# A change to a kernel

A Trainium2 kernel in raw Bass. Each change is traced through the code before it is run; then its result is given, and at the end why.

## The inputs

The reference program's inputs, by name, type and shape:

~~~text
L0_attn_x: float32 [4, 512, 128]
L0_attn_norm_w: float32 [128]
L0_attn_Wq: float32 [128, 128]
L0_attn_Wk: float32 [128, 128]
L0_attn_Wv: float32 [128, 128]
L0_attn_Wbeta: float32 [8, 128]
L0_attn_bbeta: float32 [8]
L0_attn_Wig: float32 [8, 128]
L0_attn_big: float32 [8]
L0_attn_Wog: float32 [8, 128]
L0_attn_bog: float32 [8]
L0_attn_Wout: float32 [128, 128]
L0_attn_bout: float32 [128]
L0_ffn_weight: float32 [128, 128]
L0_ffn_aux_weight1: float32 [128, 128]
L0_ffn_aux_weight2: float32 [128, 128]
L0_ffn_bias: float32 [128]
L1_attn_weight: float32 [2048, 128]
L1_ffn_router_w: float32 [128, 8]
L1_ffn_router_b: float32 [8]
L1_ffn_w1: float32 [8, 128, 512]
L1_ffn_b1: float32 [8, 512]
L1_ffn_w2: float32 [8, 512, 128]
L1_ffn_b2: float32 [8, 128]
L1_ffn_game_emb: float32 [8, 128]
L2_attn_w_qkv: float32 [128, 384]
L2_attn_wo: float32 [128, 128]
L2_attn_lambda_q1: float32 [8]
L2_attn_lambda_q2: float32 [8]
L2_attn_lambda_k1: float32 [8]
L2_attn_lambda_k2: float32 [8]
L2_attn_norm_w: float32 [16, 8]
L2_ffn_router_w: float32 [8, 128]
L2_ffn_w1: float32 [8, 128, 512]
L2_ffn_w2: float32 [8, 512, 128]
L3_attn_Wq: float32 [128, 128]
L3_attn_Wk: float32 [128, 128]
L3_attn_Wv: float32 [128, 128]
L3_attn_norm_w: float32 [8, 16]
L3_attn_Wo: float32 [128, 128]
L3_attn_bo: float32 [128]
L3_attn_diff_weight: float32 []
L3_ffn_gate_w: float32 [128, 8]
L3_ffn_w1: float32 [8, 128, 64]
L3_ffn_w2: float32 [8, 64, 128]
L3_ffn_w3: float32 [8, 128, 64]
~~~

## The kernel

This version passes the check below. Parts that the changes do not touch are left out, as marked.

~~~python
from contextlib import ExitStack
import numpy as np
import concourse.bass as bass
from concourse import mybir
F32 = mybir.dt.float32
I32 = mybir.dt.int32
U32 = mybir.dt.uint32
BF16 = mybir.dt.bfloat16
ALU = mybir.AluOpType
ACT = mybir.ActivationFunctionType
AX = mybir.AxisListType.X
P = 128
B, L, C = 4, 512, 128
NT = B * L // P
TB = L // P
LN_EPS = 1e-5
E = 8
HI = 512
IT = HI // P
# ... lines 20 to 28 left out
        self.sem = ctx.enter_context(nc.semaphore(name))
        self.start = 0
    def at(self, n):
        return n + self.start
# ... lines 33 to 35 left out
    def passed(self, n):
        self.start += n
class Chain:
    def __init__(self, eng, signal, base=0):
        self.eng, self.counted, self.base, self.n = eng, signal, base, 0
    def link(self, ins):
        self.n += 1
        ins.then_inc(self.counted.sem, 1)
        self.eng.wait_ge(self.counted.sem, self.counted.at(self.base + self.n))
def constants():
    r = np.arange(P)
    c = {"ident": np.eye(P, dtype=np.float32)}
# ... lines 48 to 96 left out
class Kernel:
    def __init__(self, nc, ctx, a, out):
# ... lines 99 to 102 left out
        sb = self.sb
        self.X = sb("X", [P, NT, C])
        self.N = sb("N", [P, NT, C])
        self.nT = sb("nT", [P, NT * P])
        self.ident = sb("ident", [P, P])
# ... lines 108 to 111 left out
        self.psum = ctx.enter_context(nc.psum_tensor("psum", [P, 8, 512], F32))
        self.banks = [self.psum[:, i, :] for i in range(8)]
# ... lines 114 to 127 left out
        self.f3d = sb("f3d", [P, IT, P])
        self.f3sel = sb("f3sel", [3 * E, IT * P])
        self.f3asked = self.f3kept = False
        self.CENTRE = sb("CENTRE", [P, P])
        self.ahead = {n: self.semaphore_of(f"ahead_{n}") for n in "turned columns".split()}
        self.ahead["scored"] = self.semaphore_of("route_scored")
        names = "fresh stats moments variance root shift rows rows_act turned ready".split()
        self.norm = {n: self.semaphore_of(f"norm_{n}") for n in names}
    def sb(self, name, shape, dt=F32, ctx=None):
        return (ctx or self.ctx).enter_context(self.nc.sbuf_tensor(name, shape, dt))
# ... lines 138 to 144 left out
    def semaphore_of(self, name):
        if name not in self.named:
            self.named[name] = Signal(self.nc, self.ctx, name)
        return self.named[name]
    def load(self):
# ... lines 150 to 153 left out
        with nc.Block() as block:
            @block.sync
            def _(sp):
                for b in range(B):
                    sp.dma_start(self.X[:, b * TB:(b + 1) * TB, :], a["x"][:, b * TB:(b + 1) * TB, :]
                                 ).then_inc(loaded[b].sem, 16)
                sp.dma_start(self.ident[:], a["ident"]).then_inc(consts.sem, 16)
# ... lines 161 to 181 left out
            def _(dve):
# ... lines 183 to 186 left out
                dve.tensor_copy(self.identb[:], self.ident[:])
                dve.tensor_scalar(self.CENTRE[:], self.ident[:], -1.0 / C, None, ALU.add).then_inc(centre.sem, 1)
# ... lines 189 to 197 left out
    def store_batch(self, sp, b):
        t = slice(b * TB, (b + 1) * TB)
        sp.dma_start(self.out[:, t, :], self.X[:, t, :]).then_inc(self.semaphore_of("stored").sem, 16)
    def store(self):
        stored = self.semaphore_of("stored")
        with self.nc.Block() as block:
            @block.sync
            def _(sp):
                sp.dma_start(self.out, self.X[:]).then_inc(stored.sem, 16)
                sp.wait_ge(stored.sem, 16)
    def moments(self, dve, b):
        S = self.norm
        for t in range(b * TB, (b + 1) * TB):
            last = dve.bn_stats(self.stats[:, t, :], self.X[:, t, :])
# ... lines 212 to 215 left out
        S = self.norm
# ... lines 217 to 221 left out
        S = self.norm
# ... lines 223 to 228 left out
    def parts_of(self, kind):
        if kind not in self.parts:
            self.parts[kind] = self.nc.dram_tensor(f"parts{kind}", (2, B, 8, P, L), BF16).ap()
# ... lines 232 to 244 left out
    def score_ahead(self, pe, done=None):
        if not self.routes:
            return
        S, banks = self.ahead, self.banks
# ... lines 249 to 254 left out
        for b in range(B):
# ... lines 256 to 259 left out
            for j in range(TB):
                last = pe.transpose(banks[b % 2][:, j * P:(j + 1) * P], self.X[:, b * TB + j, :], self.ident[:])
            last.then_inc(S["turned"].sem, 1)
# ... lines 263 to 265 left out
    def take_ahead(self, act, b):
        if not self.routes:
            return
        S = self.ahead
        act.wait_ge(S["turned"].sem, S["turned"].at(b + 1))
        act.activation(self.nT[:, b * L:(b + 1) * L], self.banks[b % 2], ACT.Copy).then_inc(S["columns"].sem, 1)
    def ahead_passed(self):
        if self.routes:
            self.ahead["turned"].passed(B)
            self.ahead["columns"].passed(B)
    def norm_scale(self, dve):
        S, rs = self.norm, self.rs
# ... lines 278 to 282 left out
    def norm_all_rows(self, act):
        S, rs = self.norm, self.rs
        self.norm_root(act)
        act.wait_ge(S["shift"].sem, S["shift"].at(1))
        for b in range(B):
            for t in range(b * TB, (b + 1) * TB):
                last = act.activation(self.N[:, t, :], self.X[:, t, :], ACT.Identity, bias=rs[:, 3, t:t + 1],
# ... lines 290 to 292 left out
        S = self.norm
# ... lines 294 to 296 left out
    def norm_rows(self, dve):
        S, rs = self.norm, self.rs
# ... lines 299 to 301 left out
        for b in range(B):
            for t in range(b * TB, (b + 1) * TB - (1 if b else 0)):
                ins = dve.tensor_scalar(self.N[:, t, :], self.X[:, t, :], self.mv[:, t, 0:1], rs[:, 2, t:t + 1],
                                        ALU.subtract, ALU.mult)
            ins.then_inc(S["rows"].sem, 1)
# ... lines 307 to 311 left out
    def norm_last_row(self, act, b):
        S, rs = self.norm, self.rs
        act.wait_ge(S["shift"].sem, S["shift"].at(1))
        t = (b + 1) * TB - 1
        act.activation(self.N[:, t, :], self.X[:, t, :], ACT.Identity, bias=rs[:, 3, t:t + 1], scale=rs[:, 2, t:t + 1]
                       ).then_inc(S["rows_act"].sem, 1)
    def norm_take(self, act, b):
        S = self.norm
        act.wait_ge(S["turned"].sem, S["turned"].at(b + 1))
# ... lines 321 to 327 left out
    def norm_turn(self, pe, b):
        S = self.norm
        self.norm_rows_done(pe, b)
        for j in range(TB):
            last = pe.transpose(self.banks[b][:, j * P:(j + 1) * P], self.N[:, b * TB + j, :], self.ident[:])
        last.then_inc(S["turned"].sem, 1)
    def norm_rows_done(self, eng, b):
        S = self.norm
# ... lines 336 to 340 left out
    def norm_passed(self):
        S = self.norm
        for n in ("variance", "root", "shift"):
            S[n].passed(1)
        for n in ("rows", "turned", "ready"):
            S[n].passed(B)
        S["rows_act"].passed(B - 1)
    def ffn0(self):
# ... lines 349 to 368 left out
        w, banks, X = self.f0w, self.banks, self.X
        fresh = self.norm["fresh"]
        with nc.Block() as block:
# ... lines 372 to 396 left out
            def _(dve):
# ... lines 398 to 408 left out
                for b in range(B):
                    dve.wait_ge(tanhed.sem, tanhed.at(b + 1))
                    s = slice(b * TB, (b + 1) * TB)
                    dve.scalar_tensor_tensor(out=X[:, s, :], in0=y[:, s, :], scalar=0.5, in1=X[:, s, :],
# ... lines 413 to 449 left out
    def gla(self):
        nc, a, X, nT, banks, psum = self.nc, self.a, self.X, self.nT, self.banks, self.psum
        stage = ExitStack()
        def sb(name, shape, dt=F32):
            return self.sb(f"g_{name}", shape, dt, stage)
# ... lines 455 to 478 left out
        HS = sb("HS", [P, 2, P])
# ... lines 480 to 500 left out
        S = {n: self.semaphore_of(f"gla_{n}") for n in names + loop_names}
        with nc.Block() as block:
# ... lines 503 to 521 left out
            def _(pe):
# ... lines 523 to 539 left out
                pe.matmul(banks[4][:, 0:P], LO[:], self.ident[:], start=False, stop=True).then_inc(S["sums"].sem, 1)
            @block.scalar
            def _(act):
# ... lines 543 to 547 left out
                act.activation(Z[:, 3], Z[:, 3], ACT.Ln, bias=1.0).then_inc(S["exps"].sem, 1)
# ... lines 549 to 556 left out
            def _(dve):
# ... lines 558 to 562 left out
                dve.tensor_tensor(X[:], X[:], BO[:].unsqueeze(1).broadcast_to([P, NT, C]), ALU.add)
# ... lines 564 to 609 left out
        def per_head(ap, it, w):
            return ap[:, bass.ds(it.tile, 1)].rearrange("p o h -> p (o h)").unsqueeze(2).broadcast_to([P, NH0, w])
        end = Item(TB - 1, B - 1)
        with nc.Block() as block:
# ... lines 614 to 620 left out
            def _(pool):
                def stage_tile(it):
                    need(pool, "proj", it, -1)
                    pool.tensor_copy(HS[:, it.p, :], nT[:, bass.ds(it.column, P)]).then_inc(S["tile"].sem, 1)
# ... lines 625 to 643 left out
            def _(pe):
                def project(it):
                    need(pe, "tile", it, 1)
                    need(pe, "vv", it, 0)
                    pe.matmul(banks[0][:, 0:W3], HS[:, it.p, :], WA[:, 0:W3], start=True, stop=True
# ... lines 649 to 657 left out
                def sums_of(it):
                    return CT[:, bass.ds(it.tile, 1), :].rearrange("r o t -> r (o t)")
                def turn(it):
                    need(pe, "rot", it, 1)
                    need(pe, "eft", it, 0)
                    for s in range(2):
                        pe.transpose(banks[3][:, s * P:(s + 1) * P], QK[:, it.b, s * P:(s + 1) * P], self.ident[:])
                    pe.matmul(banks[3][:, 2 * P:3 * P], SEL[:], sums_of(it), start=True, stop=True
                              ).then_inc(S["qkT"].sem, 1)
# ... lines 667 to 696 left out
                def step(c, b, first, last):
                    old, now, nxt, new = (Item(c, b, off, first, last) for off in (-1, 0, 1, 2))
                    sim(now)
                    if nxt.real:
                        turn(nxt)
# ... lines 702 to 712 left out
                turn(Item(0, 0))
# ... lines 714 to 718 left out
            def _(act):
                act.preload_act_table(ACT.Exp)
                def decay(it):
                    need(act, "expo", it, 1)
                    need(act, "attn", it, -3)
                    for h in range(NH0):
                        last = act.activation(D[:, it.b, h * P:(h + 1) * P], banks[1 + h // 4][:, h % 4 * P:(h % 4 + 1) * P],
                                              ACT.Exp, bias=NCUM[:, bass.ds(it.tile, 1), h].rearrange("p o -> p o"))
# ... lines 727 to 749 left out
            def _(dve):
                def early(it):
# ... lines 752 to 755 left out
                    angles = bass.ds(it.angles, 2 * C)
# ... lines 757 to 778 left out
                def state(it):
                    need(dve, "masked", it, 1)
                    dve.scalar_tensor_tensor(out=M[:, it.b, :], in0=M[:, it.b, :], scalar=MD[:, bass.ds(it.tile, 1)],
                                             in1=UM[:], op0=ALU.mult, op1=ALU.add).then_inc(S["state"].sem, 1)
                def residual(it):
                    need(dve, "outp", it, 1)
                    xt = X[:, bass.ds(it.tile, 1)].rearrange("p o c -> p (o c)")
                    dve.tensor_tensor(xt, banks[6][:, C:2 * C], xt, ALU.add).then_inc(S["x"].sem, 1)
# ... lines 787 to 815 left out
        landed.passed(48)
    def moe(self, kind):
        nc, a, X, N, nT, rt, banks = self.nc, self.a, self.X, self.N, self.nT, self.rt, self.banks
# ... lines 819 to 825 stand in the diff
        fixed = sb("fixed", [P, FIXED[kind]])
        UPTO = sb("UPTO", [P, P])
        UPTOB = sb("UPTOB", [P, P], BF16)
# ... lines 829 to 845 left out
        EQ = sb("EQ", [P, M, R], BF16)
        RHS = sb("RHS", [P, M, 2, R], BF16)
        OHS = sb("OHS", [P, M, P], BF16)
        LOW = sb("LOW", [P, R])
        SLOT = sb("SLOT", [P, 3, R])
        ROWS = sb("ROWS", [P, 2, R], I32)
        AFTER = sb("AFTER", [P, 2, R, E])
        EID = sb("EID", [P, R])
        EIDI = sb("EIDI", [P, R], I32)
# ... lines 855 to 863 stand in the diff
        YB = [N[:]] + ([] if one else [sb("YB", [P, NT, C])[:]])
        aux = [(fixed[:], f"fixed{kind}"), (UPTO[:], "upto")]
        if one:
            b1 = sb("b1", [P, E, IT])
            b2 = sb("b2", [P, NT * P])
            game = sb("game", [P, E])
            TB1 = sb("TB1", [P, R, IT, E])
            B1 = sb("B1", [P, R, IT])
            TG = sb("TG", [P, R, E])
            GAME = sb("GAME", [P, 2, R])
            OHT = sb("OHT", [P, P])
            aux += [(b1[:], "b1"), (b2[:], "b2"), (game[:], "game")]
        small = self.semaphore_of("stage_load")
        rows_dram = self.dram("rows", ((1 + NT) * P, C))
        y_dram = self.dram(f"y{kind}", ((1 + M + R) * P, C))
# ... lines 879 to 882 left out
        names = ("chosen ranked placed spread inverted indexed experts tabled turned xt up gelu "
                 "down y chosen_t bias added mixed weighed constants").split()
        S = {n: self.semaphore_of(f"moe_{n}") for n in names}
# ... lines 886 to 893 stand in the diff
        at = 0
        const = {}
        for name, n in (("over", 16), ("tri", E * E), ("cols", P), ("tile", M), ("row", 1), ("spare", R), ("slots", R)):
            const[name] = fixed[:, at:at + n]
# ... lines 898 to 903 stand in the diff
                load(sp)
                for b in range(B):
                    sp.wait_ge(self.norm["rows"].sem, self.norm["rows"].at(b + 1))
# ... lines 907 to 910 left out
                for e in range(E):
                    sp.dma_start(DOWN[:, e, :], w[e, :, HI:2 * HI]).then_inc(resident.sem, 16)
# ... lines 913 to 915 left out
                for r in range(R):
                    e = sp.value_load(EIDI[0:1, r:r + 1], min_val=0, max_val=E - 1)
                    if r >= DEEP:
# ... lines 919 to 926 stand in the diff
                        sp.dma_start(YB[k][:, b * TB:(b + 1) * TB, :],
                                     y_dram[m * P:(m + TB) * P].rearrange("(t p) c -> p t c", p=P)
                                     ).then_inc(back[b].sem, 16)
            @block.gpsimd
            def _(pool):
                pool.memset(ONESB[:], 1.0)
                pool.memset(RESET[:, :, 1:M], 1.0)
                pool.memset(RESET[:, :, 0:1], 0.0).then_inc(S["constants"].sem, 1)
                pool.wait_ge(small.sem, small.at(16 * len(aux)))
                pool.tensor_scalar(UPTOB[:], UPTO[:], 1.0, None, ALU.subtract).then_inc(S["constants"].sem, 1)
# ... lines 937 to 949 stand in the diff
                pool.wait_ge(S["indexed"].sem, S["indexed"].at(1))
                for r in range(AHEAD):
                    gather(r)
                for r in range(R):
                    scatter(r)
                    if r + AHEAD < R:
                        gather(r + AHEAD)
# ... lines 957 to 974 stand in the diff
                def down(r, e):
                    if r == 0:
                        pe.wait_ge(resident.sem, resident.at(16 * E))
                    pe.wait_ge(S["gelu"].sem, S["gelu"].at(r + 1))
# ... lines 979 to 993 stand in the diff
                        pe.matmul(banks[bank], self.identb[:], OHS[:, 0:4, :].rearrange("p m t -> p (m t)"),
                                  start=True, stop=True)
                pe.wait_ge(S["constants"].sem, S["constants"].at(2))
# ... lines 997 to 1001 left out
                if one:
# ... lines 1003 to 1005 left out
                for m in range(M):
                    pe.wait_ge(S["spread"].sem, S["spread"].at(m + 1))
                    last = pe.matmul(banks[2][:, 0:2 * R], OHS[:, m, :], RHS[:, m].rearrange("p a r -> p (a r)"),
                                     start=(m == 0), stop=(m == M - 1))
                last.then_inc(S["inverted"].sem, 1)
                pe.wait_ge(S["experts"].sem, S["experts"].at(1))
                of = expert(0)
# ... lines 1013 to 1032 stand in the diff
                self.score_ahead(pe, fresh)
            @block.scalar
            def _(act):
                best = rt[:, 2]
                self.norm_all_rows(act)
                if not one:
# ... lines 1039 to 1041 left out
                    act.activation(best[:, :, 1], best[:, :, 0], ACT.Exp).then_inc(S["powered"].sem, 1)
                else:
                    act.wait_ge(S["chosen_t"].sem, S["chosen_t"].at(1))
                    act.activation(OHT[:], banks[7][:, 0:P], ACT.Copy).then_inc(S["chosen_t"].sem, 1)
# ... lines 1046 to 1061 stand in the diff
                    for b in range(B):
                        act.wait_ge(back[b].sem, back[b].at(32))
                        if b == 0:
                            act.wait_ge(S["weighed"].sem, S["weighed"].at(1))
# ... lines 1066 to 1075 left out
            def _(dve):
# ... lines 1077 to 1093 left out
                if one:
# ... lines 1095 to 1105 left out
                if not one:
# ... lines 1107 to 1129 left out
                ch.link(dve.tensor_tensor(EQ[:], PF[:, 0].unsqueeze(2).broadcast_to([P, M, R]),
                                          const["slots"].unsqueeze(1).broadcast_to([P, M, R]), ALU.is_equal))
                dve.tensor_tensor(RHS[:, :, 0, :], EQ[:], const["tile"].unsqueeze(2).broadcast_to([P, M, R]), ALU.mult)
# ... lines 1133 to 1138 left out
                ch.link(dve.tensor_copy(LOW[:], banks[2][:, R:2 * R]))
                ch.link(dve.scalar_tensor_tensor(out=d, in0=banks[2][:, 0:R], scalar=float(P), in1=LOW[:], op0=ALU.mult,
# ... lines 1141 to 1149 left out
                if not one:
# ... lines 1151 to 1160 left out
                if one:
# ... lines 1162 to 1166 left out
                    ch.link(dve.tensor_tensor(TB1[:], is_of.unsqueeze(2).broadcast_to([P, R, IT, E]),
                                              b1[:].rearrange("p e n -> p n e").unsqueeze(1).broadcast_to([P, R, IT, E]),
                                              ALU.mult))
                    ch.link(dve.tensor_reduce(GAME[:, 0], TG[:], AX, ALU.add))
                    ch.link(dve.tensor_scalar(GAME[:, 1], GAME[:, 0], 0.1, None, ALU.mult))
# ... lines 1172 to 1205 stand in the diff
                    t = slice(b * TB, (b + 1) * TB)
                    dve.wait_ge(back[b].sem, back[b].at(16 * K))
                    if not one:
                        ch.link(dve.tensor_tensor(YB[0][:, t, :], YB[0][:, t, :],
                                                  CW[:, 0, t].unsqueeze(2).broadcast_to([P, TB, C]), ALU.mult))
                    ins = dve.tensor_tensor(X[:, t, :], YB[0][:, t, :], X[:, t, :], ALU.add)
                    if not one:
                        ch.link(ins)
                        dve.wait_ge(S["mixed"].sem, S["mixed"].at(b + 1))
                        ins = dve.tensor_tensor(X[:, t, :], YB[1][:, t, :], X[:, t, :], ALU.add)
                    ins.then_inc(fresh.sem, 1)
# ... lines 1217 to 1229 left out
        for n in ("turned", "xt", "up", "gelu", "down", "y"):
            S[n].passed(R)
        stored.passed(16 * (B + 1))
        small.passed(16 * len(aux))
        self.norm_rows_passed()
        self.moments_passed()
        self.ahead_passed()
        fresh.passed(B)
# ... lines 1238 to 1247 stand in the diff
            back[b].passed(16 * K)
        if one:
            S["tabled"].passed(1)
            S["chosen_t"].passed(2)
            S["bias"].passed(B)
            S["added"].passed(B)
# ... lines 1254 to 1259 left out
    def ffn3(self):
        nc, X, nT, cw, rt, rs, banks = self.nc, self.X, self.nT, self.cw, self.rt, self.rs, self.banks
# ... lines 1262 to 1270 left out
        SELB = self.scratch("f3selb", [3 * E, IT * P], BF16, stage)
# ... lines 1272 to 1274 left out
        hT = self.scratch("f3hT", [P, 2, IT, L], F32, stage)
        if not kept:
            FIX = self.scratch("f3fix", [P, 2, L], BF16, stage)
        S = {n: self.semaphore_of(f"f3_{n}") for n in "cols ct parts expand z tanh h".split()}
# ... lines 1279 to 1282 left out
        U = B * IT
        BANK_OF = (0, 1, 3, 2)
        counts = {}
        with nc.Block() as block:
# ... lines 1287 to 1304 left out
            def _(pe):
                def project(u):
                    b, it = divmod(u, IT)
# ... lines 1308 to 1319 left out
                def expand(u):
                    b, it = divmod(u, IT)
                    if u < 2:
                        pe.wait_ge(S["ct"].sem, S["ct"].at(u + 1))
                    elif it == 0:
# ... lines 1325 to 1329 left out
                def down(b, t):
                    out = banks[2 + (b + 1) % 2]
                    if t == 0:
                        pe.wait_ge(S["h"].sem, S["h"].at(IT * (b + 1)))
# ... lines 1334 to 1337 left out
                    for it in range(IT):
                        last = pe.matmul(out[:, t * P:(t + 1) * P], hT[:, b % 2, it, t * P:(t + 1) * P],
                                         self.f3d[:, it, :], start=(it == 0), stop=(it == IT - 1))
# ... lines 1341 to 1355 left out
                for u in range(U):
# ... lines 1357 to 1359 left out
                    if u >= IT:
                        down(u // IT - 1, u % IT)
                for t in range(TB):
                    down(B - 1, t)
# ... lines 1364 to 1398 left out
            def _(dve):
# ... lines 1400 to 1448 left out
                def hidden(u):
                    b, it = divmod(u, IT)
# ... lines 1451 to 1455 left out
                def residual(b):
                    dve.wait_ge(S["out"].sem, S["out"].at(TB * (b + 1)))
                    x = X[:, b * TB:(b + 1) * TB, :].rearrange("p t c -> p (t c)")
# ... lines 1459 to 1465 left out
                for u in range(U):
# ... lines 1467 to 1469 left out
                    if u >= 2 * IT and u % IT == 0:
                        residual(u // IT - 2)
                    if u >= 2 * IT and u % IT == 2:
                        seen(u // IT - 2)
# ... lines 1474 to 1498 left out
    def diff_attention(self, kind):
        nc, a, X, N, nT, psum, banks = self.nc, self.a, self.X, self.N, self.nT, self.psum, self.banks
# ... lines 1501 to 1506 left out
        DV = 2 * dims
        W = DV + 1
# ... lines 1509 to 1511 left out
        GW = 4 * GROUP * W
        copies = (((0, (0, 1, 2)), (1, (3, 5)), (2, (4,))), ((0, (2, 3, 4)), (1, (1, 5)), (2, (0,))))
        stage = ExitStack()
        def sb(name, shape, dt=F32):
            return self.sb(f"{name}_{kind}", shape, dt, stage)
# ... lines 1517 to 1521 left out
        MIX = sb("MIX", [P, 4])
# ... lines 1523 to 1532 left out
        V = sb("V", [P, NT, C])
        VST = sb("VST", [P, 2, TB, 2, 32])
        OT = sb("OT", [P, L])
        OS = sb("OS", [P, 2, TB, 4 * per_b, W])
        INV = sb("INV", [P, TB, 4 * per_b])
        TMP = sb("TMP", [P, TB, 4 * per_b, DV])
        RM = sb("RM", [P, 3, NT * 16])
        ON = N
        own = TMP[:].rearrange("p t x d -> p (t x d)")[:, 0:TB * C]
        G = {2: 16, 3: 1}[kind]
# ... lines 1543 to 1554 left out
        names = ("qk_proj qk_high qk_rest qk_mid qk_low vproj vready lam_dot peak reduced high_neg negated placed "
                 "shifted score exp vstage value taken gathered kept post mixed weighed tuned").split()
        S = {n: self.semaphore_of(f"at_{n}") for n in names}
# ... lines 1558 to 1588 left out
        for n in range(items):
            for i in range(16):
                ring.append(("score", n, i))
                if i in AT_PLACE and n + 1 < items:
                    ring.append(("place", n + 1, AT_PLACE.index(i)))
                if i == AT_GATHER and ended(n - 2) is not None:
                    ring.append(("gather", ended(n - 2), 0))
                if i in AT_PROJECT and split_at(n) is not None:
                    ring.append(("project", split_at(n), AT_PROJECT.index(i)))
        ring += [("gather", ended(n), 0) for n in (items - 2, items - 1) if ended(n) is not None]
        turn = {u: r for r, u in enumerate(ring)}
        def bank_of(u):
            return banks[5 + turn[u] % 3]
# ... lines 1602 to 1613 left out
        with nc.Block() as block:
            @block.sync
            def _(sp):
                done = ("qk_high", "qk_mid", "qk_low")
                load(sp)
                for b in range(B):
# ... lines 1620 to 1630 left out
                    for h in range(2):
# ... lines 1632 to 1637 left out
                        for j in range(slots):
                            to = slice(j * width, (j + 1) * width)
                            for s, dst in ((0, QS[to, b % buffers, half, :]), (1, KM[to, b % buffers, half, j % half_slots, :])):
                                src = scratch[s, b].rearrange("c (d k g) t -> k (c d) g t", k=slots, g=8)[j, :, half, :]
                                if b or s == 0:
                                    sp.dma_start(dst, src).then_inc(stacked[b % 2 * 2 + h].sem, 16)
# ... lines 1644 to 1646 left out
            def _(pe):
                def bank_free(u):
                    r = turn[u]
# ... lines 1650 to 1654 left out
                    elif user[0] == "place":
                        pe.wait_ge(S["shifted"].sem, S["shifted"].at(stacks * user[1] + user[2] + 1))
                    elif user[0] == "gather":
# ... lines 1658 to 1710 left out
                def gather(u):
# ... lines 1712 to 1717 left out
                    last.then_inc(S["gathered"].sem, 1)
# ... lines 1719 to 1743 left out
                for n in range(items):
                    for i in range(16):
# ... lines 1746 to 1748 left out
                        if i in AT_PLACE and n + 1 < items:
                            place(n + 1, AT_PLACE.index(i))
                        if i == AT_GATHER and ended(n - 2) is not None:
                            gather(ended(n - 2))
                        if i in AT_PROJECT and split_at(n) is not None:
                            u = ("project", split_at(n), AT_PROJECT.index(i))
                            bank_free(u)
                            project(u[1], u[2], bank_of(u))
                        if i in AT_VALUE and n:
                            value(n - 1, AT_VALUE.index(i))
# ... lines 1759 to 1764 left out
            def _(act):
                def high(b, s, src):
# ... lines 1767 to 1769 left out
                    act.activation(PART[:, s, 0, :], src, ACT.Copy).then_inc(S["qk_high"].sem, 1)
# ... lines 1771 to 1786 left out
                def take(u):
                    act.wait_ge(S["value"].sem, S["value"].at(GROUP * (u + 1)))
                    if u:
                        act.wait_ge(S["gathered"].sem, S["gathered"].at(u))
# ... lines 1791 to 1813 left out
                for h in range(2):
                    if h == 1:
                        act.wait_ge(stacked[0].sem, stacked[0].at(16 * 2 * slots))
                    for j in range(slots):
                        to, half = slice(j * width, (j + 1) * width), slice(4 * h, 4 * h + 4)
                        src = scratch[1, 0].rearrange("c (d k g) t -> k (c d) g t", k=slots, g=8)[j, :, half, :]
                        act.dma_start(KM[to, 0, half, j % half_slots, :], src).then_inc(stacked[h].sem, 16)
                for s in range(stacks):
                    shift(0, s)
                for n in range(items):
                    for i in range(16):
                        exp(n, i)
                        if i in AT_PLACE and n + 1 < items:
                            shift(n + 1, AT_PLACE.index(i))
                        if i == AT_TAKE and ended(n - 2) is not None:
                            take(ended(n - 2))
                        if split_at(n) is not None:
                            b = split_at(n)
                            if i in AT_PROJECT:
                                s = AT_PROJECT.index(i)
                                high(b, s, bank_of(("project", b, s)))
                            if i - 2 in AT_PROJECT:
                                mid(b, AT_PROJECT.index(i - 2))
# ... lines 1837 to 1841 left out
            def _(dve):
                mixed = Chain(dve, S["mixed"])
                def rest(b, s, src):
# ... lines 1845 to 1847 left out
                    dve.tensor_tensor(REST[:, s, :], src, PART[:, s, 0, :], ALU.subtract
# ... lines 1849 to 1857 left out
                def keep(u):
                    b, g = divmod(u, per_bg)
                    dve.wait_ge(S["gathered"].sem, S["gathered"].at(u + 1))
                    dve.tensor_copy(OS[:, b % 2, :, 4 * GROUP * g:4 * GROUP * (g + 1), :],
                                    bank_of(("gather", u, 0))[:, 0:TB * GW].rearrange("p (t j w) -> p t j w", t=TB, w=W)
                                    ).then_inc(S["kept"].sem, 1)
                def post(b, k):
# ... lines 1865 to 1873 left out
                    if k == 0:
                        ins = dve.reciprocal(inv, flat[:, :, DV])
                    elif k == 1:
                        ins = dve.tensor_scalar(odd, odd, MIX[:, 0:1], None, ALU.mult)
                    elif k == 2:
                        ins = dve.tensor_tensor(tmp, flat[:, :, 0:DV],
                                                inv.unsqueeze(2).broadcast_to([P, TB * 4 * per_b, DV]), ALU.mult)
                    elif k == 3:
                        ins = dve.tensor_tensor(ON[:, b * TB:(b + 1) * TB, :].rearrange("p t (h d) -> p (t h) d", d=DV),
                                                both[:, :, 0, :], both[:, :, 1, :], ALU.add)
                    elif k == 4:
                        on = ON[:, b * TB:(b + 1) * TB, :].rearrange("p t c -> p (t c)")
                        ins = dve.tensor_tensor(own, on, on, ALU.mult)
                    else:
                        ins = dve.tensor_reduce(RM[:, 0, b * TB * G:(b + 1) * TB * G],
                                                own.rearrange("p (x w) -> p x w", w=C // G), AX, ALU.add)
                    ins.then_inc(S["post"].sem, 1)
# ... lines 1891 to 1912 left out
                for n in range(items):
                    for i in range(8):
# ... lines 1915 to 1924 left out
                        if split_at(n) is not None and 2 * i - 1 in AT_PROJECT:
                            b, s = split_at(n), AT_PROJECT.index(2 * i - 1)
# ... lines 1927 to 1933 left out
            def _(pool):
# ... lines 1935 to 1947 left out
                def values(n):
# ... lines 1949 to 1953 left out
                    src = V[:, b * TB:(b + 1) * TB, g * 2 * DV:(g + 1) * 2 * DV]
                    at = 16 * (n % GROUP)
                    pool.tensor_copy(VST[:, n % 2, :, :, at:at + DV], src.rearrange("p t (h d) -> p t h d", h=2)
# ... lines 1957 to 1962 left out
                def bias(b):
                    s = slice(b * TB, (b + 1) * TB)
                    pool.wait_ge(S["weighed"].sem, S["weighed"].at(1))
                    pool.tensor_tensor(X[:, s, :], X[:, s, :], BO[:].unsqueeze(1).broadcast_to([P, TB, C]), ALU.add
                                       ).then_inc(S["tuned"].sem, 1)
# ... lines 1968 to 1971 left out
                for n in range(items):
# ... lines 1973 to 1985 left out
                    if kind == 3 and 1 <= n <= B:
                        bias(n - 1)
# ... lines 1988 to 2003 left out
        for n in ("taken", "gathered", "kept"):
# ... lines 2005 to 2024 left out
    def attention1(self):
        nc, a, X, N, nT, psum, banks = self.nc, self.a, self.X, self.N, self.nT, self.psum, self.banks
# ... lines 2027 to 2031 left out
        def sb(name, shape, dt=F32):
            return self.sb(f"{name}_1", shape, dt, stage)
# ... lines 2034 to 2043 left out
        scratch = nc.dram_tensor("parts1", (2, B, 6, P, L), BF16).ap()
        names = "qk_proj qk_high qk_rest qk_mid qk_low score exp value taken gathered joined inverted".split()
        S = {n: self.semaphore_of(f"at_{n}") for n in names}
# ... lines 2047 to 2060 left out
        turn = {u: r for r, u in enumerate(ring)}
# ... lines 2062 to 2071 left out
        with nc.Block() as block:
# ... lines 2073 to 2100 left out
            def _(pe):
# ... lines 2102 to 2131 left out
                def gather(n, j):
# ... lines 2133 to 2140 left out
                    last.then_inc(S["gathered"].sem, 1)
# ... lines 2142 to 2169 left out
            def _(act):
                def high(b, src):
# ... lines 2172 to 2175 left out
                    act.activation(PART[:, 0, :], src, ACT.Copy).then_inc(S["qk_high"].sem, 1)
# ... lines 2177 to 2217 left out
            def _(dve):
                def rest(b, src):
# ... lines 2220 to 2222 left out
                    dve.tensor_tensor(REST[:], src, PART[:, 0, :], ALU.subtract).then_inc(S["qk_rest"].sem, 1)
# ... lines 2224 to 2228 left out
                def take(n, j):
                    dve.wait_ge(S["value"].sem, at2("value", n, j))
                    if n:
                        dve.wait_ge(S["gathered"].sem, at2("gathered", n - 1, j))
                    dve.tensor_copy(OT[:, j, :], banks[4 + j]).then_inc(S["taken"].sem, 1)
                def join(n, j):
                    dve.wait_ge(S["gathered"].sem, at2("gathered", n, j))
# ... lines 2236 to 2292 left out
    def attention_out(self, kind, ON, WO, MIX, EX, RM, G):
        nc, X, banks = self.nc, self.X, self.banks
        fresh = self.norm["fresh"]
        step, sqrt_in, sqrt_out, ready, proj, turned, taken = (
            self.semaphore_of(f"out_{n}") for n in "step sqrt_in sqrt_out ready proj turned taken".split())
        ONT = EX[:].rearrange("p a t j l -> p (a t j l)")[:, 0:NT * C]
        W = C // G
        RM = RM[:, :, 0:NT * G]
        eps = 1e-6 if kind == 2 else float(np.finfo(np.float32).eps)
        with nc.Block() as block:
            @block.vector
            def _(dve):
                ch = Chain(dve, step)
                dve.tensor_scalar(RM[:, 1, :], RM[:, 0, :], 1.0 / W, eps, ALU.mult, ALU.add).then_inc(sqrt_in.sem, 1)
                dve.wait_ge(sqrt_out.sem, sqrt_out.at(1))
                ch.link(dve.reciprocal(RM[:, 1, :], RM[:, 2, :]))
                if kind == 2:
                    for b in range(B):
                        for t in range(TB):
                            rms = RM[:, 1, (b * TB + t) * G:(b * TB + t + 1) * G]
                            ins = dve.tensor_tensor(
# ... lines 2314 to 2316 left out
                        ins.then_inc(ready.sem, 1)
                else:
                    ch.link(dve.tensor_scalar(RM[:, 1, :], RM[:, 1, :], MIX[:, 1:2], None, ALU.mult))
                for b in range(B):
                    dve.wait_ge(proj.sem, proj.at(b + 1))
                    s = slice(b * TB, (b + 1) * TB)
                    if kind == 3:
                        for t in range(b * TB, (b + 1) * TB):
                            ins = dve.scalar_tensor_tensor(out=X[:, t, :], in0=banks[4 + b][:, (t - b * TB) * C:(t - b * TB + 1) * C],
                                                           scalar=RM[:, 1, t:t + 1], in1=X[:, t, :], op0=ALU.mult, op1=ALU.add)
                    else:
                        y = banks[4 + b].rearrange("p (t c) -> p t c", t=TB)
                        ins = dve.tensor_tensor(X[:, s, :], y, X[:, s, :], ALU.add)
                    ins.then_inc(fresh.sem, 1)
# ... lines 2331 to 2337 left out
            def _(act):
                act.wait_ge(sqrt_in.sem, sqrt_in.at(1))
                act.activation(RM[:, 2, :], RM[:, 1, :], ACT.Sqrt).then_inc(sqrt_out.sem, 1)
                if kind == 3:
                    for b in range(B):
                        act.wait_ge(turned.sem, turned.at(b + 1))
# ... lines 2344 to 2347 left out
            def _(pe):
                if kind == 3:
                    for b in range(B):
                        for j in range(TB):
                            last = pe.transpose(banks[b][:, j * P:(j + 1) * P], ON[:, b * TB + j, :], self.ident[:])
                        last.then_inc(turned.sem, 1)
                for b in range(B):
                    src = taken if kind == 3 else ready
                    pe.wait_ge(src.sem, src.at(b + 1))
# ... lines 2357 to 2379 left out
def layout(i):
# ... lines 2381 to 2389 left out
    b2 = np.zeros((E, NT, NT, P), np.float32)
# ... lines 2391 to 2394 left out
    for n in (1, 2):
        down = i[f"L{n}_ffn_w2"].reshape(E, IT, P, C).transpose(0, 2, 1, 3).reshape(E, P, IT * C)
# ... lines 2397 to 2429 left out
~~~

## The check

Each version is built for the chip and then run in the instruction-level simulator with its race detector on. The run must end, and the outputs must be finite and agree with the reference within bounds. A version can fail by a data race, a semaphore race, a deadlock, NaN or inf, wrong values, a read of memory that it has not written, or a refusal by the build. The simulator fills memory that was never written with NaN and refuses most reads of bytes that still belong to an earlier tile.

## Change 1, to the kernel above

~~~diff
--- before.py
+++ after.py
@@ -819,7 +819,10 @@
         one, K = kind == 1, kind
         M = K * NT
         R = SLOT_TILES[kind]
-        AHEAD, DEEP = 8, 5
+        AHEAD, DEEP = 12, 5
+        TURNS, UPS = 5, 2 if one else 3
+        XS, HS, YS = 6, UPS + 1, 12
+        IN_FLIGHT, OUT_FLIGHT = 6, 4
         stage = ExitStack()
         def sb(name, shape, dt=F32):
             return self.scratch(f"m_{name}", shape, dt, stage)
@@ -855,9 +858,9 @@
         W = sb("W", [P, DEEP, HI])
         DOWN = sb("DOWN", [P, E, HI])
         XG = sb("XG", [P, AHEAD, P])
-        XT = sb("XT", [P, 2, P])
-        H = sb("H", [P, 2, IT * P])
-        Y = sb("Y", [P, 3, P])
+        XT = sb("XT", [P, XS, P])
+        H = sb("H", [P, HS, IT * P])
+        Y = sb("Y", [P, YS, P])
         fix_now = not one and 2 not in self.parts
         if fix_now:
             FIX = sb("FIX", [P, 2, L], BF16)
@@ -886,8 +889,8 @@
         S |= {n: self.semaphore_of(f"route_{n}") for n in ("step", "shifted", "powered")}
         stored = self.semaphore_of("moe_stored")
         resident = self.semaphore_of("moe_resident")
-        gathered = [self.semaphore_of(f"moe_gathered{i}") for i in range(AHEAD)]
-        scattered = [self.semaphore_of(f"moe_scattered{i}") for i in range(3)]
+        gathered = [self.semaphore_of(f"moe_gathered{i}") for i in range(IN_FLIGHT)]
+        scattered = [self.semaphore_of(f"moe_scattered{i}") for i in range(OUT_FLIGHT)]
         weights = [self.semaphore_of(f"moe_weights{i}") for i in range(DEEP)]
         back = [self.semaphore_of(f"moe_back{b}") for b in range(B)]
         w = a[f"w_{kind}"]
@@ -898,6 +901,11 @@
             at += n
         s3, sr = [P, NT, E], [P, R, E]
         counts = {}
+        up_banks = [banks[i] for i in (2, 3, 4, 7)[:UPS + 1]]
+        def turn_at(r):
+            return banks[r % 2][:, 0:P]
+        def down_at(r):
+            return banks[5 + r % 2][:, 0:P]
         with nc.Block() as block:
             @block.sync
             def _(sp):
@@ -919,8 +927,8 @@
                         sp.wait_ge(S["up"].sem, S["up"].at(r - DEEP + 1))
                     sp.dma_start(W[:, r % DEEP, :], w[bass.ds(e, 1), :, 0:HI].rearrange("e p n -> p (e n)")
                                  ).then_inc(weights[r % DEEP].sem, 16)
-                for i in range(3):
-                    sp.wait_ge(scattered[i].sem, scattered[i].at(16 * len(range(i, R, 3))))
+                for i in range(OUT_FLIGHT):
+                    sp.wait_ge(scattered[i].sem, scattered[i].at(16 * len(range(i, R, OUT_FLIGHT))))
                 for b in range(B):
                     for k in range(K):
                         m = 1 + k * NT + b * TB
@@ -937,13 +945,17 @@
                 def gather(r):
                     if r >= AHEAD:
                         pool.wait_ge(S["turned"].sem, S["turned"].at(r - AHEAD + 1))
+                    elif r >= IN_FLIGHT:
+                        pool.wait_ge(gathered[r % IN_FLIGHT].sem, gathered[r % IN_FLIGHT].at(16 * (r // IN_FLIGHT)))
                     pool.indirect_dma_start(XG[:, r % AHEAD, :], None, rows_dram,
                                             bass.IndirectOffsetOnAxis(ap=ROWS[:, 0, r:r + 1].bitcast(U32), axis=0)
-                                            ).then_inc(gathered[r % AHEAD].sem, 16)
+                                            ).then_inc(gathered[r % IN_FLIGHT].sem, 16)
                 def scatter(r):
                     pool.wait_ge(S["y"].sem, S["y"].at(r + 1))
+                    if r >= OUT_FLIGHT:
+                        pool.wait_ge(scattered[r % OUT_FLIGHT].sem, scattered[r % OUT_FLIGHT].at(16 * (r // OUT_FLIGHT)))
                     pool.indirect_dma_start(y_dram, bass.IndirectOffsetOnAxis(ap=ROWS[:, 1, r:r + 1].bitcast(U32), axis=0),
-                                            Y[:, r % 3, :], None).then_inc(scattered[r % 3].sem, 16)
+                                            Y[:, r % YS, :], None).then_inc(scattered[r % OUT_FLIGHT].sem, 16)
                 if fix_now:
                     self.fill_fixed(pool, FIX)
                 pool.wait_ge(stored.sem, stored.at(16 * (B + 1)))
@@ -957,18 +969,18 @@
             @block.tensor
             def _(pe):
                 def turn(r):
-                    pe.wait_ge(gathered[r % AHEAD].sem, gathered[r % AHEAD].at(16 * (r // AHEAD + 1)))
+                    pe.wait_ge(gathered[r % IN_FLIGHT].sem, gathered[r % IN_FLIGHT].at(16 * (r // IN_FLIGHT + 1)))
                     if r >= 2:
                         pe.wait_ge(S["xt"].sem, S["xt"].at(r - 1))
-                    pe.transpose(banks[r % 2][:, 0:P], XG[:, r % AHEAD, :], self.ident[:]).then_inc(S["turned"].sem, 1)
+                    pe.transpose(turn_at(r), XG[:, r % AHEAD, :], self.ident[:]).then_inc(S["turned"].sem, 1)
                 def up(r):
                     pe.wait_ge(S["xt"].sem, S["xt"].at(r + 1))
                     pe.wait_ge(weights[r % DEEP].sem, weights[r % DEEP].at(16 * (r // DEEP + 1)))
-                    if r >= 2:
-                        pe.wait_ge(S["gelu"].sem, S["gelu"].at(r - 1))
+                    if r > UPS:
+                        pe.wait_ge(S["gelu"].sem, S["gelu"].at(r - UPS))
                     for it in range(IT):
-                        last = pe.matmul(banks[2 + r % 2][:, it * P:(it + 1) * P], W[:, r % DEEP, it * P:(it + 1) * P],
-                                         XT[:, r % 2, :], start=True, stop=True)
+                        last = pe.matmul(up_banks[r % len(up_banks)][:, it * P:(it + 1) * P], W[:, r % DEEP, it * P:(it + 1) * P],
+                                         XT[:, r % XS, :], start=True, stop=True)
                     last.then_inc(S["up"].sem, 1)
                 def expert(r):
                     return pe.value_load(EIDI[0:1, r:r + 1], min_val=0, max_val=E - 1)
@@ -979,15 +991,15 @@
                     if r >= 2:
                         pe.wait_ge(S["y"].sem, S["y"].at(r - 1))
                     for it in range(IT):
-                        last = pe.matmul(banks[4 + r % 2][:, 0:P], H[:, r % 2, it * P:(it + 1) * P], DOWN[:, bass.ds(e, 1), it * P:(it + 1) * P].rearrange("p e n -> p (e n)"),
+                        last = pe.matmul(down_at(r), H[:, r % HS, it * P:(it + 1) * P], DOWN[:, bass.ds(e, 1), it * P:(it + 1) * P].rearrange("p e n -> p (e n)"),
                                          start=(it == 0), stop=(it == IT - 1))
                     last.then_inc(S["down"].sem, 1)
                 def bias(b):
                     if b == 0:
                         pe.wait_ge(S["chosen_t"].sem, S["chosen_t"].at(2))
-                    if b >= 2:
-                        pe.wait_ge(S["added"].sem, S["added"].at(b - 1))
-                    pe.matmul(banks[6 + b % 2], OHT[:], b2[:, b * L:(b + 1) * L], start=True, stop=True
+                    if b:
+                        pe.wait_ge(S["added"].sem, S["added"].at(b))
+                    pe.matmul(banks[7], OHT[:], b2[:, b * L:(b + 1) * L], start=True, stop=True
                               ).then_inc(S["bias"].sem, 1)
                 def unread(bank, n):
                     for _ in range(n):
@@ -1013,20 +1025,26 @@
                 turn(0)
                 turn(1)
                 up(0)
+                turn(2)
+                turn(3)
+                up(1)
+                turn(4)
+                for r in range(2, UPS):
+                    up(r)
                 for r in range(R):
-                    if r + 2 < R:
-                        turn(r + 2)
-                    if r + 1 < R:
-                        up(r + 1)
+                    if r + TURNS < R:
+                        turn(r + TURNS)
+                    if r + UPS < R:
+                        up(r + UPS)
                     down(r, of)
                     if r + 1 < R:
                         of = expert(r + 1)
-                    if one and r in (2, 3, 6, 7):
-                        bias((2, 3, 6, 7).index(r))
+                    if one and r in (2, 4, 6, 8):
+                        bias((2, 4, 6, 8).index(r))
                 if self.routes:
                     unread(3, 12)
-                    for i in range(3):
-                        pe.wait_ge(scattered[i].sem, scattered[i].at(16 * len(range(i, R, 3))))
+                    for i in range(OUT_FLIGHT):
+                        pe.wait_ge(scattered[i].sem, scattered[i].at(16 * len(range(i, R, OUT_FLIGHT))))
                     unread(3, 10)
                     pe.wait_ge(back[0].sem, back[0].at(16 * K))
                     unread(3, 6)
@@ -1046,16 +1064,16 @@
                 act.preload_act_table(ACT.Gelu)
                 for r in range(R):
                     act.wait_ge(S["up"].sem, S["up"].at(r + 1))
-                    if r >= 2:
-                        act.wait_ge(S["down"].sem, S["down"].at(r - 1))
+                    if r >= HS:
+                        act.wait_ge(S["down"].sem, S["down"].at(r - HS + 1))
                     if one:
                         if r == 0:
                             act.wait_ge(S["tabled"].sem, S["tabled"].at(1))
                         for it in range(IT):
                             s = slice(it * P, (it + 1) * P)
-                            last = act.activation(H[:, r % 2, s], banks[2 + r % 2][:, s], ACT.Gelu, bias=B1[:, r, it:it + 1])
+                            last = act.activation(H[:, r % HS, s], up_banks[r % len(up_banks)][:, s], ACT.Gelu, bias=B1[:, r, it:it + 1])
                     else:
-                        last = act.activation(H[:, r % 2, :], banks[2 + r % 2], ACT.Gelu)
+                        last = act.activation(H[:, r % HS, :], up_banks[r % len(up_banks)], ACT.Gelu)
                     last.then_inc(S["gelu"].sem, 1)
                 act.preload_act_table(ACT.Sqrt)
                 if not one:
@@ -1172,34 +1190,36 @@
                     dve.tensor_reduce(B1[:], TB1[:], AX, ALU.add).then_inc(S["tabled"].sem, 1)
                 def xt(r):
                     dve.wait_ge(S["turned"].sem, S["turned"].at(r + 1))
-                    if r >= 2:
-                        dve.wait_ge(S["up"].sem, S["up"].at(r - 1))
-                    src = banks[r % 2][:, 0:P]
+                    if r >= XS:
+                        dve.wait_ge(S["up"].sem, S["up"].at(r - XS + 1))
+                    src = turn_at(r)
                     if one:
-                        ins = dve.tensor_scalar(XT[:, r % 2, :], src, GAME[:, 1, r:r + 1], None, ALU.add)
+                        ins = dve.tensor_scalar(XT[:, r % XS, :], src, GAME[:, 1, r:r + 1], None, ALU.add)
                     else:
-                        ins = dve.tensor_copy(XT[:, r % 2, :], src)
+                        ins = dve.tensor_copy(XT[:, r % XS, :], src)
                     ins.then_inc(S["xt"].sem, 1)
                 def y(r):
                     dve.wait_ge(S["down"].sem, S["down"].at(r + 1))
-                    if r >= 3:
-                        dve.wait_ge(scattered[r % 3].sem, scattered[r % 3].at(16 * (r // 3)))
-                    dve.tensor_scalar(Y[:, r % 3, :], banks[4 + r % 2][:, 0:P], 0.5 if one else 1.0, None, ALU.mult
+                    if r >= YS:
+                        before = r - YS
+                        dve.wait_ge(scattered[before % OUT_FLIGHT].sem,
+                                    scattered[before % OUT_FLIGHT].at(16 * (before // OUT_FLIGHT + 1)))
+                    dve.tensor_scalar(Y[:, r % YS, :], down_at(r), 0.5 if one else 1.0, None, ALU.mult
                                       ).then_inc(S["y"].sem, 1)
                 def add_bias(b):
                     t = slice(b * TB, (b + 1) * TB)
                     dve.wait_ge(S["bias"].sem, S["bias"].at(b + 1))
-                    dve.scalar_tensor_tensor(out=X[:, t, :], in0=banks[6 + b % 2].rearrange("p (t c) -> p t c", t=TB),
+                    dve.scalar_tensor_tensor(out=X[:, t, :], in0=banks[7].rearrange("p (t c) -> p t c", t=TB),
                                              scalar=0.5, in1=X[:, t, :], op0=ALU.mult, op1=ALU.add
                                              ).then_inc(S["added"].sem, 1)
-                xt(0)
-                xt(1)
+                for r in range(TURNS):
+                    xt(r)
                 for r in range(R):
-                    if r + 2 < R:
-                        xt(r + 2)
+                    if r + TURNS < R:
+                        xt(r + TURNS)
                     y(r)
-                    if one and r in (3, 4, 7, 8):
-                        add_bias((3, 4, 7, 8).index(r))
+                    if one and r in (3, 5, 7, 9):
+                        add_bias((3, 5, 7, 9).index(r))
                 if one:
                     dve.wait_ge(S["added"].sem, S["added"].at(B))
                 for b in range(B):
@@ -1238,10 +1258,10 @@
         if fix_now:
             self.fixed_set.passed(1)
         resident.passed(16 * E)
-        for i in range(AHEAD):
-            gathered[i].passed(16 * len(range(i, R, AHEAD)))
-        for i in range(3):
-            scattered[i].passed(16 * len(range(i, R, 3)))
+        for i in range(IN_FLIGHT):
+            gathered[i].passed(16 * len(range(i, R, IN_FLIGHT)))
+        for i in range(OUT_FLIGHT):
+            scattered[i].passed(16 * len(range(i, R, OUT_FLIGHT)))
         for i in range(DEEP):
             weights[i].passed(16 * len(range(i, R, DEEP)))
         for b in range(B):
~~~

### Trace

1. Inventory, in diff order.
- Constants: `AHEAD` 8→12; new `TURNS`=5, `UPS`=2 (kind 1) or 3, `XS`=6, `HS`=`UPS`+1, `YS`=12, `IN_FLIGHT`=6, `OUT_FLIGHT`=4.
- Buffers: XG 12, XT 6, H 3 or 4, Y 12 slots.
- Semaphores: 6 `gathered`, 4 `scattered`.
- PSUM: up on banks 2,3,4(,7), turn on 0,1, down on 5,6.
- SP: final waits over 4 scatter semaphores.
- Pool: gather gains an `elif` wait; scatter gains a wait.
- PE: turn/up/down/bias indices, bias on bank 7, new prologue and lookahead.
- ACT: H slots and up banks.
- DVE: xt, y, add_bias slots, lookahead 5.
- End: `passed` counts follow 6 and 4.

2. Space. XG grows 4×512 = 2048 bytes, XT 2048, Y 9×512 = 4608, H 2048 (kind 1) or 4096 (kind 2): 10752 or 12800 bytes per partition. Many allocations are left out, so the total cannot be formed; nothing printed shows an overflow.

3. PSUM of the up stage. `up(r)` writes `up_banks[r % len(up_banks)]` with `UPS+1` banks. Kind 1: up(3) reuses up(0)'s bank 2 and waits `gelu` at 1, so ACT has read it. Kind 2: up(4) reuses bank 2 and also waits `gelu` at 1. General r: the bank's last user is r-UPS-1, and the wait is gelu ≥ r-UPS. These agree. For the tail, `unread(3, 12)` follows down(R-1), which waited for gelu R. Closed.

4. Turn and down banks. turn(r) waits xt ≥ r-1, hence xt(r-2), the bank's last reader. down(r) waits y ≥ r-1, hence y(r-2), on bank 5 or 6. Closed. What routing last did with banks 4 to 7 is partly in omitted lines. For bank 7 in kind 1, ACT's copy of `banks[7][:, 0:P]` increments `chosen_t`, and bias(0) waits for 2.

5. XT, H and Y reuse. xt(6) waits up ≥ 1, so up(0) has read slot 0. GELU at r = HS waits down ≥ 1. y(12) needs scatter(0): before = 0, `scattered[0]` ≥ 16. y(16): before = 4, semaphore 0, needs 32. Could a later scatter fill that count? scatter(4) first waits `scattered[0]` ≥ 16, and scatter(8) waits 32, so each batch of 16 belongs to exactly one scatter. The three slot checks hold.

6. Deadlock. PE prologue: turn 0, 1, up 0, turn 2 (xt ≥ 1), turn 3, up 1, turn 4, and up 2 for kind 2. DVE issues xt 0 to 4 first, so these advance. At r=0: turn(5) needs xt ≥ 4, then up(UPS), down(0). DVE: xt(5) needs turned ≥ 6, then y(0). At a middle trip r=6: turn(11) needs xt(9), which DVE issues before y(5); up(6+UPS) needs gelu(5); down(6) needs y(4). No wait points forward. At the end, guards drop turn and xt at the same r+5 < R.

7. Bias. bias(1) follows down(4) on PE and waits added ≥ 1. DVE's add_bias(0) follows y(3), which needs only down(3) and xt(8), from PE trip 3. bias(3) at trip 8 waits add_bias(2) after y(7). The single bank 7 is serialised by those waits. No cycle, no conflict.

8. Gather, first trips. `gathered` now repeats every 6 while XG slots repeat every 12. gather(6) to gather(11) take the `elif`: gather(6) waits `gathered[0]` ≥ 16, that is gather(0) landed. Up to r=11 one DMA at a time is on each semaphore.

9. Gather from r=12. The first branch is taken instead: `if r >= AHEAD: pool.wait_ge(S["turned"].sem, ... r - AHEAD + 1)`. gather(12) waits turned ≥ 1, which proves turn(0), hence gather(0). It increments `gathered[12 % 6]` = `gathered[0]`, whose previous user is gather(6), not gather(0). The `elif` is skipped, so no direct wait for gather(6) exists. Is gather(6) known to have landed by another path?

10. Indirect path. Pool order is gathers 0 to 11, then scatter(0), gather(12). scatter(0) waits y ≥ 1; y(0) follows down(0). Before down(0), PE issued turn 0 to 5 and `up(UPS)`. turn(5) waited for gather(5). turn(6) is issued in trip r=1, after down(0). DVE gives the same bound: xt(5) precedes y(0), xt(6) follows it. So the path proves gathers 0 to 5 and stops one short of gather(6). gather(11)'s own wait was for `gathered[5]`, gather(5).

11. General trip. gather(r+12) follows y(r), which proves gathers through r+5; the semaphore's previous user is r+6. At r=3: gather(15) shares `gathered[3]` with gather(9), while only gathers through 8 are proven. The extra scatter wait does not apply before r=4. The shortfall stands at r = 0 to 3. R comes from `SLOT_TILES[kind]`, not printed; with M=16 token tiles in kind 1, 32 in kind 2, and eight experts, R above 12 is expected.

12. Consequence. turn(6) waits `gathered[0]` ≥ 32. Increments 17 to 32 should be gather(6)'s, but gather(12) may be in flight at the same time, posting onto the same semaphore. The Trainium skill's DMA page states that two DMAs in flight sharing one semaphore let the count be filled by early completions of the later one, and that the same engine or queue does not order DMA completion. So queue order on Pool does not rescue it. Nothing orders gather(12)'s increments after turn(6)'s wait either.

13. Removed ordering. Before the change, gather(8) waited turned ≥ 1, turn(0) having waited on the very semaphore `gathered[0]` that gather(8) increments. Splitting slot count from semaphore count removed that match for r ≥ 12.

14. Weighing. Slots, banks and program order close. The gather semaphores do not: turn(6)'s wait can be met by increments of gather(6) or gather(12), on the printed lines, on any schedule as far as ordering goes. A stale XG read would follow from the same fault, but the ambiguous wait is met first. The forecast is a semaphore race; the remaining doubt is whether the detector objects when gather(6) in practice lands long before.

Verdict before the run: it fails with a semaphore race (chance of passing: 12 in 100).

### Result

The version failed with a semaphore race.

~~~text
SemaphoreRace: Pool (I-2688) increments semaphore 187:moe_gathered0 from 32 to 48 and is not ordered after PE (I-2961)'s wait for it >= 32, which can be met by Pool (I-2660) (incremented it to 32) and also by this update: on hardware the wait may pass after either.
~~~

## Trying a fix

Steps 9 to 12 found this fault. Pool's I-2688 is gather(12), taking `moe_gathered0` from 32 to 48; I-2660 is gather(6), which took it to 32; PE's I-2961 is turn(6), waiting for 32. The `elif` must become an independent `if`.

~~~diff
--- before.py
+++ after.py
@@ -946,5 +946,5 @@
                     if r >= AHEAD:
                         pool.wait_ge(S["turned"].sem, S["turned"].at(r - AHEAD + 1))
-                    elif r >= IN_FLIGHT:
+                    if r >= IN_FLIGHT:
                         pool.wait_ge(gathered[r % IN_FLIGHT].sem, gathered[r % IN_FLIGHT].at(16 * (r // IN_FLIGHT)))
                     pool.indirect_dma_start(XG[:, r % AHEAD, :], None, rows_dram,
~~~

gather(12) now waits for `gathered[0]` at 32, so its increments follow all of gather(6)'s, which turn(6) counts. The same holds for every r from 6 on, and the wait on `turned` still guards the XG slot. The awaited gather is already issued, so no cycle arises. `scatter` already has both waits, and the `passed` counts are unchanged. The remaining risk is a hidden fault in the omitted uses of banks 4 to 7. Chance of passing: 88 in 100.

The patched version passed the check.

The run confirms the forecast: the race is gone and no other fault shows in the simulator (the patched version was not run on a chip). The patch cures the fault and keeps all the new buffers, banks and lookahead. It gives up only the overlap of two gathers on one semaphore, which `IN_FLIGHT` = 6 already implies. `scatter` has its matching wait under a separate `if`, so the printed lines show no other place to mend.

## Why change 1 failed

The rule is the one that step 12 takes from the Trainium skill's DMA page: a count on a shared semaphore that is short of the DMAs' total identifies the DMAs it counts only if the next one on it starts after they have landed. Before the change, slots and semaphores both numbered eight, so the `turned` wait guarded both. A chip could let turn(6) read XG slot 6 before it has landed; no run on a chip has tested this.

The trace in hindsight. The forecast before the run was right. Steps 8 to 12 decided it, and the message settles the doubt of step 14 whether the detector objects.

Step 13 holds for the old order. Step 4 leaves open what the omitted routing lines last did with banks 4 to 7; the patched version, which leaves those lines alone, passes, and that settles it for the simulator. The growth in step 2 recounts to 10752 and 12800 bytes, and the build's success settles the space. Step 11 expected R above 12; the third gather on the semaphore confirms it.

To carry over. When a change gives DMAs fewer semaphores than buffer slots and a wait takes less than their total, check for every trip, past the slot count too, that each DMA the wait does not count is issued only after those it counts are known complete; an `elif` can drop that ordering once the slot wait begins.
